# A change to a kernel

A Trainium2 kernel in raw Bass. Each change is traced through the code before it is run; then its result is given, and at the end why.

## The inputs

From the reference program:

~~~python
kernel_name = 'mk_gnn_preln_d4_gnn_r8_64db58'
~~~

The reference program's inputs, by name, type and shape:

~~~text
x: float32 [12500, 128]
src: int32 [200000]
dst: int32 [200000]
edge_weight: float32 [200000]
node_vec1: float32 [12500, 1]
L0_gnn_W1: float32 [128, 256]
L0_gnn_b1: float32 [256]
L0_gnn_W2: float32 [256, 128]
L0_gnn_b2: float32 [128]
L1_gnn_W: float32 [128, 128]
L1_gnn_b: float32 [128]
L2_gnn_W: float32 [128, 128]
L2_gnn_b: float32 [128]
L3_gnn_Wf: float32 [256, 1]
L3_gnn_bf: float32 [1]
L3_gnn_f_gamma: float32 [1]
L3_gnn_f_beta: float32 [1]
L3_gnn_Wg: float32 [4, 256, 32]
L3_gnn_bg: float32 [4, 32]
L3_gnn_g_gamma: float32 [4, 32]
L3_gnn_g_beta: float32 [4, 32]
L3_gnn_n_gamma: float32 [128]
L3_gnn_n_beta: float32 [128]
~~~

## The kernel

This version passes the check below. Parts that the changes do not touch are left out, as marked.

~~~python
from contextlib import ExitStack
import concourse.bass as bass
import concourse.mybir as mybir
P = 128
F = 128
GT = 8
SLOTS = 4 * GT
READY_STEP = 4
RGROUPS = 8
LEAD = 4
Z_RGROUPS = 4
Z_LEAD = 2
# ... lines 13 to 15 left out
HALF = 16
BODY = 2 * HALF
CW = 7
ACW = F + 2
ZW = ACW + 1
# ... lines 21 to 29 left out
class Steps:
    def __init__(self, eng, sem, start, per_round):
        self.eng, self.sem, self.start, self.n, self.per_round = eng, sem, start, 0, per_round
    def __call__(self, ins):
        self.n += 1
        ins.then_inc(self.sem, 1)
        self.eng.wait_ge(self.sem, self.start + self.n)
    def end(self):
        assert self.n == self.per_round, self.n
def gnn_kernel(nc, x, src, dst, edge_weight, node_vec1, L0_W1, L0_b1, L0_W2, L0_b2, L1_W, L1_b, L2_W, L2_b,
# ... lines 40 to 42 left out
    DVE, PE = mybir.EngineType.DVE, mybir.EngineType.PE
    N, E = x.shape[0], src.shape[0]
# ... lines 45 to 47 left out
    NW = -(-N // P)
# ... lines 49 to 59 left out
    CHUNKS = NW // CW
# ... lines 61 to 75 left out
    CC = CW * F
    SCW = F + 1
    ctx = ExitStack()
    with ctx:
        def sb(name, shape, dt=f32):
            return ctx.enter_context(nc.sbuf_tensor(name, shape, dt))
        def sem(name):
            return ctx.enter_context(nc.semaphore(name))
# ... lines 84 to 92 left out
        xs = sb("xs", [P, NW, F])
        acc = sb("acc", [P, NW + 1, ACW])
# ... lines 95 to 102 left out
        work_flat = sb("work", [P, 2 * HALF * P])
# ... lines 104 to 109 left out
        ident = sb("ident", [P, P])
        ones = sb("ones", [P, P])
# ... lines 112 to 115 left out
        is_node = sb("is_node", [P, NW])
# ... lines 117 to 134 left out
        wide = sb("wide", [P, 4, SCW])
        eps_ln = sb("eps_ln", [P, 1])
        small = sb("small", [P, 14, NW + 1])
# ... lines 138 to 141 left out
        bank = [psum[:, b, :] for b in range(8)]
        sums_flat, weights_flat = (psum[:, b:b + ACC_BANKS, :].rearrange("p b f -> p (b f)") for b in (0, ACC_BANKS))
        psum_slots = psum[:].rearrange("p b (k f) -> p (b k) f", f=F)
        s_onehot = sem("onehot_built")
        s_prod = sem("product_done")
        s_added = sem("product_added")
        s_tick = sem("tick")
        def dyn(ap, start, n):
            return ap[:, bass.ds(start, n)]
        def windows(ap, w, n=1):
            return ap[:, bass.ds(w, n), 0:F]
        def node_rows(tab, c):
            return tab[bass.ds(c * CW * P, CW * P), :].rearrange("(w p) f -> p w f", p=P)
        def over_f(ap, n=CW):
            return ap.unsqueeze(2).to_broadcast([P, n, F])
        def over_w(ap, n=CW):
            return ap.unsqueeze(1).to_broadcast([P, n, F])
        def chunk(ap):
            return ap.rearrange("p (w f) -> p w f", f=F)
        def skewed(eng, *phases, n=CHUNKS):
            lag = max(l for l, _ in phases)
            begin = lag + 2 + lag % 2
            rounds = (n - begin) // 2
            def straight(steps):
                for t in steps:
                    for l, phase in phases:
                        if 0 <= t - l < n:
                            phase(t - l, (t - l) % 2, (t - l) // 2)
            straight(range(begin))
            with eng.Fori(0, rounds) as i:
                for b in range(2):
                    for l, phase in phases:
                        k = begin + b - l
                        phase(2 * i + k, k % 2, i + k // 2)
            straight(range(begin + 2 * rounds, n + lag))
        def after(eng, *waits):
            for s, v in waits:
                if not (isinstance(v, int) and v <= 0):
                    eng.wait_ge(s, v)
        def gate(eng, *waits):
            after(eng, *waits)
            eng.sem_inc(s_tick, 1)
        s_const, s_pad, s_rows, s_last, s_weights, s_x, s_src, s_srcf, s_srct, s_srck = (sem(n) for n in (
            "const", "pad", "rows_copied", "last_loaded", "weights", "x_loaded", "src_loaded", "src_float", "src_transposed",
            "src_kept"))
        found_in = [sem(f"found{h}") for h in range(2)]
        got_in = [[sem(f"got_{k}{h}") for h in range(2)] for k in ("dst", "weight")]
        s_lastb, s_lastc, s_dve, s_cnt, s_pe, s_wrows = (sem(n) for n in (
            "last_wide", "last_kept", "setup_dve", "rooted", "setup_pe", "weights_copied"))
        s_cmp, s_idx, s_conv, s_low, s_in, s_ptr, s_item = (sem(n) for n in (
            "tiles_before", "tile_numbers", "tile_dst_float", "edges_before", "edges_before_summed", "row_pointers", "item_tiles"))
        s_tabs, s_tabt, s_tabk, s_win, s_act = (sem(n) for n in (
            "item_numbers", "item_numbers_transposed", "item_numbers_kept", "item_numbers_in", "setup_act"))
        s_dlrow, s_tr, s_kept, s_dlkept = (sem(n) for n in ("dl_row", "transposed", "weights_kept", "dl_kept"))
        s_dlout = [sem(f"dl_out{h}") for h in range(2)]
# ... lines 197 to 240 left out
        with nc.Block() as block:
            @block.gpsimd
            def _(pool):
# ... lines 244 to 248 left out
                nc.gpsimd.memset(xs[:, NW - 1, :], 0.0).then_inc(s_pad, 1)
# ... lines 250 to 288 left out
            def _(sp):
# ... lines 290 to 305 left out
                else:
                    sp.sem_inc(s_src, 16)
# ... lines 308 to 326 left out
            def _(act):
# ... lines 328 to 344 left out
                for to, of in loads:
                    act.dma_start(to, of).then_inc(s_weights, 16)
                act.wait_ge(s_rows, 4 * 16)
                act.dma_start(xs[:, 0:NW - 1, :], x[0:(NW - 1) * P, :].rearrange("(w p) f -> p w f", p=P)).then_inc(s_x, 16)
                act.dma_start(xs[0:TAIL, NW - 1, :], x[(NW - 1) * P:N, :]).then_inc(s_x, 16)
# ... lines 350 to 364 left out
                nc.scalar.activation(deg_r, deg, ACT.Sqrt).then_inc(s_cnt, 1)
# ... lines 366 to 373 left out
                def keep_weights(g, h, _):
                    gate(act, (s_tr, g + 1))
                    nc.scalar.copy(dyn(ew_tab, g * P, P), bank[0][:, 0:P]).then_inc(s_kept, 1)
# ... lines 377 to 380 left out
            def _(dve):
# ... lines 382 to 394 left out
                def count_tiles(c, h, _):
                    for k in range(CW):
                        w = c * CW + k
                        gate(dve, (s_cmp, w - 1))
                        nc.vector.tensor_scalar(junk16[(h * CW + k) % 2], last_b, dyn(node_id, w, 1), 0.0, ALU.is_lt, ALU.add,
                                                accum_out=dyn(tile_cnt, w, 1)).then_inc(s_cmp, 1)
                    gate(dve, (s_cmp, c * CW + CW))
                    nc.vector.tensor_scalar(tile_idx[:, h * CW:(h + 1) * CW], dyn(tile_cnt, c * CW, CW), 0.0, None, ALU.add).then_inc(s_idx, 1)
                def count_edges(c, h, _):
                    dve.wait_ge(s_conv, c + 1)
                    nc.vector.tensor_tensor(lower[:, h], found[:, h],
                                            dyn(node_id, c * CW, CW).unsqueeze(2).to_broadcast([P, CW, F]), ALU.is_lt).then_inc(s_low, 1)
                    dve.wait_ge(s_low, c + 1)
                    nc.vector.tensor_reduce(in_tile[:, h * CW:(h + 1) * CW], lower[:, h], AX.X, ALU.add).then_inc(s_in, 1)
                    dve.wait_ge(s_in, c + 1)
                    nc.vector.scalar_tensor_tensor(dyn(row_ptr, c * CW, CW), dyn(tile_cnt, c * CW, CW), float(P),
                                                   in_tile[:, h * CW:(h + 1) * CW], ALU.mult, ALU.add).then_inc(s_ptr, 1)
                skewed(dve, (2, count_edges), (0, count_tiles))
                dve.wait_ge(s_ptr, CHUNKS)
# ... lines 414 to 446 left out
                def keep_dl(g, h, _):
                    gate(dve, (s_tr, g + 1))
                    nc.vector.tensor_scalar(dyn(dl_tab, g * P, P), bank[1][:, 0:P], 0.0, None, ALU.add).then_inc(s_dlkept, 1)
                def find_dl(g, h, g2):
                    after(dve, (s_dlout[h], 16 * g2))
                    dve.wait_ge(got_in[0][h], 16 * g2 + 16)
                    nc.vector.tensor_scalar(dl_row[h], got[h][:, 0, :].bitcast(i32), dyn(item_w128, g, 1), None,
                                            ALU.subtract).then_inc(s_dlrow, 1)
                def stage_tiles(g, h, _):
                    after(dve, (s_tr, g - 1))
                    nc.vector.tensor_scalar(tcol[:, h:h + 1], dyn(item_t, g, 1), 0, None, ALU.add).then_inc(s_item, 1)
# ... lines 458 to 462 left out
            def _(pe):
                pe.wait_ge(s_const, 1)
                pe.wait_ge(s_lastc, 1)
                for c in range(0, TROWS, 512):
                    n = min(512, TROWS - c)
                    nc.tensor.matmul(bank[c // 512][:, 0:n], ones[0:1, :], last_f[:, c:c + n], start=True, stop=True).then_inc(s_lastb, 1)
                pe.wait_ge(s_weights, 16 * 17)
                nc.tensor.transpose(bank[6][:, 0:F], wload[:, 0, :], ident[:])
                nc.tensor.transpose(bank[6][:, F:2 * F], wload[:, 1, :], ident[:]).then_inc(s_pe, 1)
# ... lines 472 to 487 left out
                def transpose_group(g, h, g2):
# ... lines 489 to 492 left out
                    nc.tensor.transpose(bank[0][:, 0:P], got[h][:, 1, :], ident[:]).then_inc(s_tr, 1)
                skewed(pe, (0, transpose_group), n=IG)
        PSPLIT = [(0, 4), (4, CW)]
        buffers = [b[:, k * CC:(k + 1) * CC] for b in (work_flat, ring_flat, onehot_flat, zbuf_flat) for k in range(4)]
        def one_window(ap, w):
            return windows(ap, w).rearrange("p w f -> p (w f)")
        class LayerNorm:
            s_stats, s_mv, s_root, s_inv, s_r, s_rb, s_relu = (sem(f"norm_{k}") for k in (
# ... lines 501 to 504 left out
            def variance(self, dve, c, h):
                for k in range(CW):
                    last = nc.vector.bn_stats(stats[:, k, :], one_window(xs, c * CW + k))
                last.then_inc(self.s_stats, 1)
# ... lines 509 to 512 left out
            def root(self, act, c, h):
                act.wait_ge(self.s_mv, self.base + c + 1)
                nc.scalar.activation(self.std[h], mv[:, h, :, 1], ACT.Sqrt, bias=eps_ln[:]).then_inc(self.s_root, 1)
            def factors(self, dve, c, h):
                r, b = self.r[h], self.b[h]
                after(dve, (self.s_relu, self.base + c - 1))
                dve.wait_ge(self.s_root, self.base + c + 1)
                nc.vector.reciprocal(r, self.std[h]).then_inc(self.s_inv, 1)
                dve.wait_ge(self.s_inv, self.base + c + 1)
                nc.vector.tensor_tensor(r, r, dyn(self.scale, c * CW, CW), ALU.mult).then_inc(self.s_r, 1)
                dve.wait_ge(self.s_r, self.base + c + 1)
                nc.vector.scalar_tensor_tensor(b, mv[:, h, :, 0], -1.0, r, ALU.mult, ALU.mult).then_inc(self.s_rb, 1)
            def relu(self, act, c, h):
                gate(act, (self.s_rb, self.base + c + 1))
                for k in range(CW):
                    last = nc.scalar.activation(self.to(c, h, k), one_window(xs, c * CW + k), ACT.Relu,
                                                bias=self.b[h][:, k:k + 1], scale=self.r[h][:, k:k + 1])
# ... lines 530 to 532 left out
        def to_acc(c, h, k):
# ... lines 534 to 549 left out
        s_stored = sem("table_stored")
        s_stored_of = [sem(f"table_stored{h}") for h in range(2)]
        def store_tables(sp, before, ready):
            with sp.Fori(0, CHUNKS) as c:
                gate(sp, ready(c))
                sp.dma_start(node_rows(table, c), windows(acc, c * CW, CW)).then_inc(s_stored, 16)
            sp.wait_ge(s_stored, 16 * CHUNKS * (before + 1))
        gathered = [sem(f"gathered{k}") for k in range(RGROUPS)]
        s_landed = [sem(f"rows_landed{no}") for no in range(PASSES)]
        s_free = [sem(f"rows_free{no}") for no in range(PASSES)]
# ... lines 560 to 574 left out
        def relay_rows(sp, no, groups, lead, s_done, done0):
            def landed(g):
                sp.wait_ge(gathered[g % RGROUPS], landed_count(no, g))
                sp.sem_inc(s_landed[no], 1)
            for g in range(lead):
                landed(g)
            for g in range(TGROUPS):
                if g + lead < TGROUPS:
                    landed(g + lead)
                if g + groups < TGROUPS:
# ... lines 585 to 587 left out
                    sp.sem_inc(s_free[no], 1)
# ... lines 589 to 602 left out
        s_cleared, s_evicted = (sem(n) for n in ("banks_cleared", "windows_evicted"))
        s_open = [sem(f"windows_open{no}") for no in range(4)]
# ... lines 605 to 610 left out
        def pass_over_edges(no, weighted, count_weights):
            items0 = no * NI
            with nc.Block() as block:
# ... lines 614 to 631 left out
                def _(act):
                    def fill(g):
                        sums, held = acc_group(g)
                        last = nc.scalar.copy(held, sums)
                        if count_weights:
                            sums, held = weight_group(g)
# ... lines 638 to 642 left out
                    for g in range(GROUPS):
# ... lines 644 to 646 left out
                        sums, held = acc_group(g)
                        last = nc.scalar.copy(sums, held)
                        if count_weights:
                            sums, held = weight_group(g)
# ... lines 651 to 678 left out
        s_mask, s_b2 = (sem(n) for n in ("ln0_mask", "ln0_bias"))
        ln = LayerNorm(0, deg_r, to_acc)
        with nc.Block() as block:
            @block.vector
            def _(dve):
                nc.vector.tensor_tensor(deg_r, dinv[:], is_node[:], ALU.mult).then_inc(s_mask, 1)
                dve.wait_ge(s_mask, 1)
                def variance(c, h, _):
                    dve.sem_inc(s_tick, 1)
# ... lines 688 to 699 left out
            def _(sp):
                for k, b in enumerate((L0_b2, L1_b, L2_b)):
                    sp.dma_start(wide[:, k, 0:F], b.partition_broadcast(P)).then_inc(s_b2, 16)
# ... lines 703 to 705 left out
        s_v, s_y, s_tr, s_kept, s_hid, s_h1, s_lin, s_rows, s_root = (sem(n) for n in (
# ... lines 707 to 710 left out
        with nc.Block() as block:
            @block.gpsimd
            def _(pool):
                def scale(c, h, _):
                    gate(pool, (s_tr, c - 1))
                    nc.gpsimd.tensor_tensor(chunk(y[h]), windows(acc, c * CW, CW), over_f(dyn(dinv, c * CW, CW)), ALU.mult).then_inc(s_y, 1)
                skewed(pool, (0, scale))
            @block.vector
            def _(dve):
                step = Steps(dve, s_v, 0, 4)
                step(nc.vector.tensor_scalar(deg, acc[:, 0:NW, F], TINY, None, ALU.max))
                dve.wait_ge(s_root, 1)
# ... lines 723 to 755 left out
            def _(act):
                act.wait_ge(s_v, 1)
                nc.scalar.activation(deg_r, deg, ACT.Sqrt).then_inc(s_root, 1)
# ... lines 759 to 773 left out
        s_y, s_x, s_tot, s_zero = (sem(n) for n in ("l1_scaled", "l1_x", "l1_total", "l1_zero"))
        h_out, zeros, y = buffers[0:2], buffers[2], buffers[4:6]
        ln = LayerNorm(1, is_node, lambda c, h, k: h_out[h][:, k * F:(k + 1) * F])
        with nc.Block() as block:
            @block.vector
            def _(dve):
                def add_conv(c, h, _):
                    gate(dve, (s_y, c + 1))
                    xc = windows(xs, c * CW, CW)
                    nc.vector.tensor_tensor(xc, xc, chunk(y[h]), ALU.add).then_inc(s_x, 1)
# ... lines 784 to 786 left out
                skewed(dve, (1, lambda c, h, _: ln.factors(dve, c, h)), (0, add_conv), (0, variance))
                dve.wait_ge(s_tot, CHUNKS + 1)
                nc.vector.tensor_copy(wide[:, 0, 0:F], bank[0][:, 0:F])
            @block.scalar
            def _(act):
                def relu(c, h, c2):
                    after(act, (s_tot, c - 1), (s_stored_of[h], 16 * c2))
                    ln.relu(act, c, h)
                def clear(c, h, _):
                    gate(act, (s_y, c + 1))
                    nc.scalar.copy(windows(acc, c * CW, CW), chunk(zeros))
                act.wait_ge(s_zero, 1)
                skewed(act, (1, relu), (0, clear), (0, lambda c, h, _: ln.root(act, c, h)))
            @block.gpsimd
            def _(pool):
                nc.gpsimd.memset(zeros, 0.0).then_inc(s_zero, 1)
                def scale(c, h, _):
                    gate(pool, (s_x, c - 1))
                    nc.gpsimd.tensor_tensor(chunk(y[h]), windows(acc, c * CW, CW), over_f(dyn(dinv, c * CW, CW)), ALU.mult).then_inc(s_y, 1)
                def add_bias(c, h, _):
                    gate(pool, ln.done(c))
                    nc.gpsimd.tensor_tensor(windows(xs, c * CW, CW), windows(xs, c * CW, CW), over_w(wide[:, 1, 0:F]), ALU.add)
                skewed(pool, (0, scale), (3, add_bias))
            @block.tensor
            def _(pe):
                pe.wait_ge(s_zero, 1)
                nc.tensor.matmul(bank[0][:, 0:F], ones[:], zeros[:, 0:F], start=True, stop=False, skip_group_check=True)
                def total(c, h, _):
                    after(pe, ln.done(c))
                    for k in range(CW):
                        last = nc.tensor.matmul(bank[0][:, 0:F], ones[:], h_out[h][:, k * F:(k + 1) * F],
                                                start=False, stop=False, skip_group_check=True)
                    last.then_inc(s_tot, 1)
                skewed(pe, (0, total))
                nc.tensor.matmul(bank[0][:, 0:F], ones[:], zeros[:, 0:F], start=False, stop=True, skip_group_check=True).then_inc(s_tot, 1)
            @block.sync
            def _(sp):
                def store(c, h, _):
                    gate(sp, ln.done(c))
                    sp.dma_start(node_rows(table, c), chunk(h_out[h])).then_inc(s_stored_of[h], 16)
                skewed(sp, (0, store))
                for h in range(2):
                    sp.wait_ge(s_stored_of[h], 16 * (CHUNKS // 2))
        pass_over_edges(2, weighted=False, count_weights=False)
        s_y, s_sq, s_sum, s_norm, s_max, s_rn, s_tr, s_kept, s_lin, s_x, s_mask = (sem(n) for n in (
            "l2_difference", "l2_square", "l2_squares_summed", "l2_norm", "l2_norm_guarded", "l2_inverse_norm",
            "l2_transposed", "l2_kept", "l2_linear", "l2_x", "l2_mask"))
        y, squares, y_t = buffers[0:2], buffers[4:6], buffers[8:10]
        sumsq, norm, rnorm = ([small[:, k, h * CW:(h + 1) * CW] for h in range(2)] for k in range(3, 6))
        ln = LayerNorm(2, deg_r, to_acc)
        with nc.Block() as block:
            @block.gpsimd
            def _(pool):
                def difference(c, h, _):
                    gate(pool, (s_sq, c - 1), (s_tr, c - 1))
                    nc.gpsimd.tensor_tensor(chunk(y[h]), over_w(wide[:, 0, 0:F]), windows(acc, c * CW, CW), ALU.subtract).then_inc(s_y, 1)
                def add_bias(c, h, _):
                    gate(pool, ln.done(c))
                    nc.gpsimd.tensor_tensor(windows(xs, c * CW, CW), windows(xs, c * CW, CW), over_w(wide[:, 2, 0:F]), ALU.add)
                skewed(pool, (0, difference), (4, add_bias))
            @block.vector
            def _(dve):
                nc.vector.tensor_tensor(deg_r, dinv2[:], is_node[:], ALU.mult).then_inc(s_mask, 1)
                dve.wait_ge(s_mask, 1)
                def sum_squares(c, h, _):
                    dve.wait_ge(s_sq, c + 1)
                    nc.vector.tensor_reduce(sumsq[h], chunk(squares[h]), AX.X, ALU.add).then_inc(s_sum, 1)
                def inverse_norm(c, h, _):
# ... lines 855 to 857 left out
                    nc.vector.reciprocal(rnorm[h], norm[h]).then_inc(s_rn, 1)
                def add_linear(c, h, _):
                    gate(dve, (s_rn, c + 1), (s_lin, c + 1))
                    for b, (k0, k1) in enumerate(PSPLIT):
                        for k in range(k0, k1):
                            xw = one_window(xs, c * CW + k)
                            last = nc.vector.scalar_tensor_tensor(xw, bank[2 + b][:, (k - k0) * F:(k - k0 + 1) * F],
                                                                  rnorm[h][:, k:k + 1], xw, ALU.mult, ALU.add)
# ... lines 866 to 869 left out
                skewed(dve, (1, sum_squares), (3, lambda c, h, _: ln.factors(dve, c, h)), (2, inverse_norm), (2, add_linear), (2, variance))
            @block.tensor
            def _(pe):
                def transpose(c, h, _):
                    after(pe, (s_y, c + 1), (s_kept, c))
                    transpose_chunk(y[h], s_tr)
                def linear(c, h, _):
                    after(pe, (s_kept, c + 1), (s_x, c))
                    linear_chunk(y_t[h], w_l1[:], s_lin)
                skewed(pe, (0, transpose), (1, linear))
            @block.scalar
            def _(act):
                def square(c, h, _):
                    gate(act, (s_y, c + 1), (s_sum, c - 1))
                    nc.scalar.activation(squares[h], y[h], ACT.Square).then_inc(s_sq, 1)
                def norm_root(c, h, _):
                    gate(act, (s_sum, c + 1), (s_rn, c - 1))
                    nc.scalar.activation(norm[h], sumsq[h], ACT.Sqrt).then_inc(s_norm, 1)
# ... lines 888 to 890 left out
                skewed(act, (3, lambda c, h, _: ln.root(act, c, h)), (2, norm_root), (0, square), (0, keep),
# ... lines 892 to 896 left out
        s_y, s_tr, s_kept, s_lin, s_x, s_htr, s_hkept, s_proj, s_kept1, s_kept2, s_added_h = (sem(n) for n in (
            "l3_agg_scaled", "l3_transposed", "l3_kept", "l3_linear", "l3_x", "l3_h_transposed", "l3_h_kept", "l3_projected",
            "l3_first_kept", "l3_rest_kept", "l3_h_added"))
        y, y_t, h_out, h_t = (buffers[k:k + 2] for k in (0, 2, 8, 10))
        pstage = [ring_flat[:, h * CW * ACW:(h + 1) * CW * ACW].rearrange("p (w f) -> p w f", f=ACW) for h in range(2)]
        ZSPLIT = [(k, min(k + 2, CW)) for k in range(0, CW, 2)]
# ... lines 903 to 906 left out
        def projections(b, part):
            k0, k1 = ZSPLIT[b]
            return z_banks[b][:, 0:2 * F * (k1 - k0)].rearrange("p (w a f) -> p w a f", a=2, f=F)[:, :, part, :]
        ln = LayerNorm(3, is_node, lambda c, h, k: h_out[h][:, k * F:(k + 1) * F])
        with nc.Block() as block:
            @block.gpsimd
            def _(pool):
                def scale(c, h, _):
                    gate(pool, (s_tr, c - 1))
                    nc.gpsimd.tensor_tensor(chunk(y[h]), windows(acc, c * CW, CW), over_f(dyn(dinv2, c * CW, CW)), ALU.mult).then_inc(s_y, 1)
                def add_h(c, h, _):
                    gate(pool, ln.done(c))
                    nc.gpsimd.tensor_tensor(windows(xs, c * CW, CW), windows(xs, c * CW, CW), chunk(h_out[h]), ALU.add).then_inc(s_added_h, 1)
                skewed(pool, (0, scale), (3, add_h))
            @block.vector
            def _(dve):
                def keep_projections(c, h, c2):
                    gate(dve, (s_proj, c + 1), (s_stored_of[h], 16 * (CHUNKS // 2) + 16 * c2))
                    for b in range(2, 4):
                        k0, k1 = ZSPLIT[b]
                        nc.vector.tensor_copy(pstage[h][:, k0:k1, 0:F], projections(b, 0))
                        nc.vector.tensor_scalar(windows(acc, c * CW + k0, k1 - k0), projections(b, 1), 0.0, None, ALU.add)
                    nc.vector.tensor_copy(pstage[h][:, :, F], scores[:, :, 0])
                    nc.vector.tensor_scalar(acc[:, bass.ds(c * CW, CW), F], scores[:, :, 1], 0.0, None, ALU.add).then_inc(s_kept2, 1)
                def add_linear(c, h, _):
                    gate(dve, (s_lin, c + 1))
                    for b, (k0, k1) in enumerate(PSPLIT):
                        v = windows(xs, c * CW + k0, k1 - k0)
                        last = nc.vector.tensor_tensor(v, v, chunk(bank[2 + b][:, 0:(k1 - k0) * F]), ALU.add)
# ... lines 936 to 939 left out
                skewed(dve, (2, lambda c, h, _: ln.factors(dve, c, h)), (1, add_linear), (1, variance), (4, keep_projections))
            @block.tensor
            def _(pe):
                def transpose(c, h, _):
                    after(pe, (s_y, c + 1), (s_kept, c), (s_hkept, c - 3))
                    transpose_chunk(y[h], s_tr)
                def linear(c, h, _):
                    after(pe, (s_kept, c + 1), (s_x, c))
                    linear_chunk(y_t[h], w_l2[:], s_lin)
                def transpose_h(c, h, _):
                    ahead = min(c + 4, CHUNKS) if isinstance(c, int) else c + 4
                    after(pe, ln.done(c), (s_hkept, c), (s_kept, ahead))
                    transpose_chunk(h_out[h], s_htr)
                def project(c, h, _):
                    after(pe, (s_hkept, c + 1), (s_kept1, c), (s_kept2, c))
                    for b, (k0, k1) in enumerate(ZSPLIT):
                        for k in range(k0, k1):
                            of_t = h_t[h][:, k * F:(k + 1) * F]
                            nc.tensor.matmul(z_banks[b][:, (k - k0) * 2 * F:(k - k0 + 1) * 2 * F], of_t, w_z[:, :, 0:F], start=True, stop=True)
                            last = nc.tensor.matmul(scores[:, k, :], of_t, w_z[:, :, F], start=True, stop=True)
                    last.then_inc(s_proj, 1)
                skewed(pe, (0, transpose), (1, linear), (3, transpose_h), (4, project))
            @block.scalar
            def _(act):
# ... lines 964 to 966 left out
                def relu(c, h, _):
                    after(act, (s_htr, c - 1), (s_added_h, c - 1))
# ... lines 969 to 972 left out
                def keep_projections(c, h, c2):
                    gate(act, (s_proj, c + 1), (s_stored_of[h], 16 * (CHUNKS // 2) + 16 * c2))
                    for b in range(2):
                        k0, k1 = ZSPLIT[b]
                        nc.scalar.copy(pstage[h][:, k0:k1, 0:F], projections(b, 0))
                        nc.scalar.copy(windows(acc, c * CW + k0, k1 - k0), projections(b, 1))
                    nc.scalar.copy(pstage[h][:, :, SCW], dyn(node_w, c * CW, CW)).then_inc(s_kept1, 1)
                skewed(act, (2, lambda c, h, _: ln.root(act, c, h)), (0, keep), (3, keep_h), (2, relu), (4, keep_projections))
            @block.sync
            def _(sp):
# ... lines 983 to 985 left out
                skewed(sp, (0, store))
                for h in range(2):
                    sp.wait_ge(s_stored_of[h], 16 * CHUNKS)
        s_dl, s_compared, s_masked, s_in, s_gram, s_gram0, s_ones = (sem(n) for n in (
            "z_dst", "z_dst_compared", "z_masks", "z_in_window", "z_gram", "z_gram_cleared", "z_ones"))
        s_zout = [sem(f"z_out{h}") for h in range(2)]
        s_scores = sem("z_scores")
# ... lines 993 to 995 left out
        dl_wide = work_flat[:].rearrange("p (h e) -> p h e", h=2)
        gram = bank[7][:, 0:ZW]
# ... lines 998 to 1002 left out
        with nc.Block() as block:
# ... lines 1004 to 1010 left out
            def _(dve):
                def compare(q, j):
# ... lines 1013 to 1018 left out
                    if j == 0:
                        dve.wait_ge(s_in, q + 1)
                        nc.vector.scalar_tensor_tensor(in_win[:, q % 2, :], d, float(P), low, ALU.is_lt, ALU.mult).then_inc(s_masked, 1)
                nc.vector.memset(zbuf[:, :, :, ACW], 1.0).then_inc(s_ones, 1)
                for j in range(PARTS):
                    compare(0, j)
                for q in range(HALVES):
# ... lines 1026 to 1029 left out
                    if q >= 2:
                        dve.wait_ge(s_zout[h], 16 * (q // 2))
                        dve.wait_ge(s_scores, q - 1)
                        dve.wait_ge(s_gram, (q - 1) * HALF)
                    for u in range(HALF):
# ... lines 1035 to 1038 left out
                        nc.vector.scalar_tensor_tensor(zbuf[:, h, u, 0:ACW], dyn(ring_flat, slots[u], ACW), in_win[:, h, u:u + 1],
                                                       bank[n % Z_BANKS][:, 0:ACW], ALU.mult, ALU.add).then_inc(s_added, 1)
# ... lines 1041 to 1043 left out
            def _(pe):
                nc.tensor.matmul(gram, zero_row[:, 0:P], zero_row[:, 0:ZW], start=True, stop=False, skip_group_check=True).then_inc(s_gram0, 1)
                pe.wait_ge(s_ones, 1)
                def multiply(n):
                    h, u = n // HALF % 2, n % HALF
                    pe.wait_ge(s_added, PSLOTS + n + 1)
                    nc.tensor.matmul(gram, zbuf[:, h, u, 0:F], zbuf[:, h, u, :], start=False, stop=n == NI - 1,
                                     skip_group_check=True).then_inc(s_gram, 1)
                for q in range(HALVES):
                    at = pair_values(pe, WIN, q, (NW - 1) * ACW)
                    for u in range(HALF):
# ... lines 1055 to 1059 left out
                        nc.tensor.matmul(bank[n % Z_BANKS][:, 0:ACW], onehot_t[:, q % 2, u * P:(u + 1) * P],
                                         dyn(acc_flat, at[u], ACW), start=True, stop=True).then_inc(s_prod, 1)
# ... lines 1062 to 1066 left out
            def _(act):
# ... lines 1068 to 1073 left out
                for q in range(HALVES):
# ... lines 1075 to 1082 left out
                    nc.scalar.copy(weight_tab[:, q * HALF:(q + 1) * HALF], zbuf[:, h, :, SCW]).then_inc(s_scores, 1)
# ... lines 1084 to 1086 left out
        s_v, s_root, s_wide, s_silu, s_exp, s_sums = (sem(n) for n in ("bn_steps", "bn_root", "bn_wide", "bn_silu", "bn_exp", "bn_sums"))
        mean, var, scale_r, shift_r = (rows[:, k, :] for k in (RT0, RT1, RT2, RT3))
        z_stats = bank[5]
        scores_sq = work_flat[:, 0:NI]
        diagonal = work_flat[:, NI:NI + P]
        z_col, s_col, sq_col = (work_flat[:, NI + P + k:NI + P + k + 1] for k in range(3))
        with nc.Block() as block:
            @block.vector
            def _(dve):
                nc.vector.tensor_tensor(diagonal, gram[:, 0:P], ident[:], ALU.mult)
                nc.vector.tensor_copy(z_col, gram[:, ACW:ZW])
                step = Steps(dve, s_v, 0, 17)
                step(nc.vector.tensor_reduce(s_col, score_tab, AX.X, ALU.add))
                step(nc.vector.tensor_tensor(scores_sq, score_tab, score_tab, ALU.mult))
                step(nc.vector.tensor_reduce(sq_col, scores_sq, AX.X, ALU.add))
                dve.wait_ge(s_sums, 1)
                step(nc.vector.tensor_scalar(mean, z_stats[0:1, 0:SCW], 1.0 / E, None, ALU.mult))
                step(nc.vector.tensor_scalar(var, z_stats[0:1, SCW:2 * SCW], 1.0 / E, None, ALU.mult))
                step(nc.vector.tensor_tensor(scale_r, mean, mean, ALU.mult))
                step(nc.vector.tensor_tensor(var, var, scale_r, ALU.subtract))
                step(nc.vector.tensor_scalar(var, var, 0.0, None, ALU.max))
                dve.wait_ge(s_root, 1)
                step(nc.vector.reciprocal(var, var))
                step(nc.vector.tensor_tensor(scale_r, var, rows[:, GAMMA, :], ALU.mult))
                step(nc.vector.tensor_tensor(mean, mean, rows[:, BGF, :], ALU.add))
                step(nc.vector.tensor_tensor(shift_r, rows[:, BGF, :], mean, ALU.subtract))
                step(nc.vector.tensor_tensor(shift_r, shift_r, scale_r, ALU.mult))
                step(nc.vector.tensor_tensor(shift_r, shift_r, rows[:, BETA, :], ALU.add))
                dve.wait_ge(s_wide, 1)
                step(nc.vector.tensor_copy(wide[:, 0:2, :], bank[6][:, 0:2 * SCW].rearrange("p (a f) -> p a f", a=2)))
                step(nc.vector.tensor_scalar(score_tab, score_tab, wide[:, 0, F:SCW], wide[:, 1, F:SCW], ALU.mult, ALU.add))
                nc.vector.memset(acc[:, 0:NW // 2, 0:SCW], 0.0)
                for b in (ring, zbuf[:].rearrange("p h u f -> p (h u) f")):
                    nc.vector.memset(b[:, :, F:SCW], 1.0)
                dve.wait_ge(s_exp, 1)
                step(nc.vector.scalar_tensor_tensor(weight_tab[:], score_tab, HUGE, weight_tab[:], ALU.min, ALU.mult))
                step.end()
            @block.gpsimd
            def _(pool):
                nc.gpsimd.memset(acc[:, NW // 2:NW + 1, 0:SCW], 0.0)
            @block.scalar
            def _(act):
                act.wait_ge(s_v, 8)
                nc.scalar.activation(var, var, ACT.Sqrt, bias=eps_ln[0:1, :]).then_inc(s_root, 1)
                act.wait_ge(s_v, 16)
# ... lines 1132 to 1135 left out
            def _(pe):
                pe.wait_ge(s_v, 3)
                nc.tensor.matmul(z_stats[0:1, 0:F], z_col, ident[:], start=True, stop=True, skip_group_check=True)
                nc.tensor.matmul(z_stats[0:1, F:SCW], ones[:, 0:1], s_col, start=True, stop=True, skip_group_check=True)
                nc.tensor.matmul(z_stats[0:1, SCW:SCW + F], ones[:, 0:1], diagonal, start=True, stop=True, skip_group_check=True)
                nc.tensor.matmul(z_stats[0:1, SCW + F:2 * SCW], ones[:, 0:1], sq_col, start=True, stop=True, skip_group_check=True).then_inc(s_sums, 1)
                pe.wait_ge(s_v, 14)
                nc.tensor.matmul(bank[6][:, 0:2 * SCW], ones[0:1, :], rows[:, RT2:RT3 + 1, :].rearrange("p a f -> p (a f)"),
                                 start=True, stop=True).then_inc(s_wide, 1)
        s_z = [sem(f"msg_z{h}") for h in range(2)]
        s_scaled, s_bn, s_bn2, s_msg = (sem(n) for n in ("msg_scaled", "msg_bn", "msg_bn_rest", "msg_ready"))
# ... lines 1147 to 1149 left out
        z_in = work_flat[:].rearrange("p (h u f) -> p h u f", h=2, f=F)
        msg = [b[:, h * HALF:(h + 1) * HALF, :] for b in (ring[:], zbuf[:].rearrange("p h u f -> p (h u) f")) for h in range(2)]
        MROUNDS = HALVES // 4
        assert MROUNDS * 4 == HALVES
        BY_POOL = 14
        SHIFT_AT = 10
        oh0 = (no - 1) * HALVES
        with nc.Block() as block:
            @block.sync
            def _(sp):
                def load_z(h, q):
                    sp.dma_start(z_in[:, h], zrows[bass.ds(q, 1), :, :].rearrange("o p (u f) -> p (o u) f", f=F)).then_inc(s_z[h], 16)
                load_z(0, 0)
                load_z(1, 1)
                with sp.Fori(0, ROUNDS - 1) as i:
                    for h in range(2):
                        gate(sp, (s_scaled, 2 * i + h + 1))
                        load_z(h, 2 * i + h + 2)
            @block.gpsimd
            def _(pool):
                with pool.Fori(0, MROUNDS) as i:
                    for b in range(4):
                        q = 4 * i + b
                        gate(pool, (s_added, PSLOTS + added0 - 4 * HALF + (q + 1) * HALF))
                        pool.wait_ge(s_z[b % 2], 32 * i + 16 * (b // 2) + 16)
                        nc.gpsimd.tensor_tensor(msg[b][:, :, 0:F], z_in[:, b % 2], over_w(wide[:, 0, 0:F], HALF), ALU.mult).then_inc(s_scaled, 1)
                        pool.wait_ge(s_scaled, q + 1)
                        some = msg[b][:, 0:BY_POOL, 0:F]
                        nc.gpsimd.tensor_tensor(some, some, over_w(wide[:, 1, 0:F], BY_POOL), ALU.add).then_inc(s_bn, 1)
            @block.scalar
            def _(act):
                with act.Fori(0, MROUNDS) as i:
                    for b in range(4):
                        q = 4 * i + b
                        gate(act, (s_bn, q + 1), (s_bn2, q + 1))
                        nc.scalar.activation(msg[b][:, :, 0:F], msg[b][:, :, 0:F], ACT.Silu).then_inc(s_msg, 1)
            @block.vector
            def _(dve):
                def matrix(h, q, u):
                    col = q * HALF + u
                    ins = nc.vector.tensor_scalar(onehot[:, h * HALF + u, :], iota_col[:], dyn(dl_tab, col, 1),
                                                  dyn(weight_tab, col, 1), ALU.is_equal, ALU.mult)
                    if u in (HALF // 2 - 1, HALF - 1):
                        ins.then_inc(s_onehot, 1)
                def shift_rest(b, q):
                    dve.wait_ge(s_scaled, q + 1)
                    rest = msg[b][:, BY_POOL:HALF, 0:F]
                    nc.vector.tensor_tensor(rest, rest, over_w(wide[:, 1, 0:F], HALF - BY_POOL), ALU.add).then_inc(s_bn2, 1)
                def step(i, b, ahead):
                    q = 4 * i + b
                    h = b % 2
                    at = item_windows(dve, q)
                    for u in range(HALF):
                        if ahead == 2 and u == SHIFT_AT:
                            shift_rest((b + 2) % 4, q + 2)
                        if ahead >= 1:
                            matrix(1 - h, q + 1, u)
                        n = q * HALF + u
                        dve.wait_ge(s_prod, items0 + n + 1)
                        dve.wait_ge(s_added, PSLOTS + added0 + n)
                        a = acc_flat[:, bass.ds(at[u], SCW)]
                        nc.vector.tensor_tensor(a, a, bank[u % PSLOTS][:, 0:SCW], ALU.add).then_inc(s_added, 1)
                for u in range(HALF):
                    matrix(0, 0, u)
                for q in range(2):
                    shift_rest(q, q)
                with dve.Fori(0, MROUNDS - 1) as i:
                    for b in range(4):
                        step(i, b, 2)
                for b in range(4):
                    step(MROUNDS - 1, b, min(2, 3 - b))
            @block.tensor
            def _(pe):
                with pe.Fori(0, MROUNDS) as i:
                    for b in range(4):
                        q = 4 * i + b
                        pe.wait_ge(s_msg, q + 1)
                        for u in range(HALF):
                            if u in (0, HALF // 2):
                                pe.wait_ge(s_onehot, oh0 + 2 * q + 1 + u // (HALF // 2))
# ... lines 1230 to 1324 stand in the diff
                sp.wait_ge(s_wide, 32)
                sp.wait_ge(s_out, 16 * (CHUNKS + 1))
_INS = ["x", "src", "dst", "edge_weight", "node_vec1", "L0_gnn_W1", "L0_gnn_b1", "L0_gnn_W2", "L0_gnn_b2", "L1_gnn_W", "L1_gnn_b",
        "L2_gnn_W", "L2_gnn_b", "L3_gnn_Wf", "L3_gnn_bf", "L3_gnn_f_gamma", "L3_gnn_f_beta", "L3_gnn_Wg", "L3_gnn_bg",
        "L3_gnn_g_gamma", "L3_gnn_g_beta", "L3_gnn_n_gamma", "L3_gnn_n_beta"]
def kernel(**inputs):
    import numpy as np
    import concourse.bacc as bacc
    from concourse.bass_utils import run_bass_kernel_spmd
    nc = bacc.Bacc("TRN2", target_bir_lowering=False, num_devices=1)
    arrays, args = {}, []
    for name in _INS:
        a = np.ascontiguousarray(inputs[name])
        arrays[f"in_{name}"] = a
        args.append(nc.dram_tensor(f"in_{name}", a.shape, mybir.dt.from_np(a.dtype), kind="ExternalInput").ap())
    out = nc.dram_tensor("out", arrays["in_x"].shape, mybir.dt.float32, kind="ExternalOutput").ap()
    gnn_kernel(nc, *args, out)
    r = run_bass_kernel_spmd(nc, [arrays], core_ids=[0])
    return r.results[0]["out"]
~~~

## The check

Each version is built for the chip and then run in the instruction-level simulator with its race detector on. The run must end, and the outputs must be finite and agree with the reference within bounds. A version can fail by a data race, a semaphore race, a deadlock, NaN or inf, wrong values, a read of memory that it has not written, or a refusal by the build. The simulator fills memory that was never written with NaN and refuses most reads of bytes that still belong to an earlier tile.

## Change 1, to the kernel above

~~~diff
--- before.py
+++ after.py
@@ -1230,95 +1230,89 @@
                             pe.wait_ge(s_added, added0 + q * HALF + u + 1)
                             nc.tensor.matmul(bank[u % PSLOTS][:, 0:SCW], onehot[:, b % 2 * HALF + u, :], msg[b][:, u, 0:SCW],
                                              start=True, stop=True).then_inc(s_prod, 1)
-        s_v, s_h, s_tot, s_cen, s_sq, s_root, s_wide, s_zero, s_beta, s_scaled, s_y, s_y2, s_out = (sem(n) for n in (
-            "end_steps", "end_h", "end_total", "end_centred", "end_square", "end_root", "end_wide", "end_zero", "end_beta",
-            "end_scaled", "end_y", "end_y_rest", "end_out"))
-        no_sums = buffers[2][:, 0:F]
-        squares = buffers[0:2]
-        den, inv = small[:, 0, 0:NW], small[:, 1, 0:NW]
-        mean, factor, gamma, beta = (wide[:, k, 0:F] for k in range(4))
-        BY_DVE = 4
+        s_v, s_ones, s_h, s_gram, s_stats, s_root, s_wide, s_shift, s_shifted, s_scaled, s_out = (sem(n) for n in (
+            "end_steps", "end_ones", "end_h", "end_gram", "end_stats", "end_root", "end_wide", "end_shift", "end_x_shifted",
+            "end_scaled", "end_out"))
+        s_y = sem("end_y")
+        den, inv, h_col = small[:, 0, 0:NW], small[:, 1, 0:NW], small[:, 2, 0:1]
+        mean, var, gamma, beta = (wide[:, k, 0:F] for k in range(4))
+        gram = bank[0][:, 0:SCW]
+        sums = bank[1][:, 0:2 * F]
+        factor = bank[2][:, 0:F]
+        stats_in = work_flat[:, 0:2 * F]
+        mean_sq = work_flat[:, 2 * F:3 * F]
+        shift_row = work_flat[:, 3 * F:4 * F]
+        scaled = [[bank[4 + 2 * h + b][:, 0:(k1 - k0) * F] for b, (k0, k1) in enumerate(PSPLIT)] for h in range(2)]
         with nc.Block() as block:
             @block.vector
             def _(dve):
                 step = Steps(dve, s_v, 0, 2)
                 step(nc.vector.tensor_tensor(den, acc[:, 0:NW, F], no_edges[:], ALU.add))
+                nc.vector.memset(acc[:, 0:NW, F], 1.0).then_inc(s_ones, 1)
                 step(nc.vector.reciprocal(inv, den))
                 step.end()
-                dve.sem_inc(s_tick, 1)
-                with dve.Fori(0, CHUNKS) as c:
+                for c in range(CHUNKS):
                     hc = windows(acc, c * CW, CW)
-                    nc.vector.tensor_tensor(hc, hc, over_f(dyn(inv, c * CW, CW)), ALU.mult).then_inc(s_h, 1)
-                step = Steps(dve, s_v, 2, 2)
-                dve.wait_ge(s_tot, CHUNKS + 1)
-                step(nc.vector.tensor_scalar(mean, bank[0][:, 0:F], 1.0 / N, None, ALU.mult))
-                with dve.Fori(0, CHUNKS - 1) as c:
-                    hc = windows(acc, c * CW, CW)
-                    nc.vector.tensor_tensor(hc, hc, over_w(mean), ALU.subtract).then_inc(s_cen, 1)
-                hc = acc[:, NW - CW:NW, 0:F]
-                step(nc.vector.tensor_tensor(hc, hc, over_w(mean), ALU.subtract))
+                    nc.vector.tensor_tensor(hc, hc, over_f(inv[:, c * CW:(c + 1) * CW]), ALU.mult).then_inc(s_h, 1)
+                step = Steps(dve, s_v, 2, 9)
+                dve.wait_ge(s_gram, 1)
+                nc.vector.tensor_tensor(stats_in[:, 0:F], gram[:, 0:F], ident[:], ALU.mult)
+                step(nc.vector.tensor_copy(h_col, gram[:, F:SCW]))
+                step(nc.vector.tensor_scalar(stats_in[:, F:2 * F], ident[:], h_col, None, ALU.mult))
+                dve.wait_ge(s_stats, 1)
+                nc.vector.tensor_scalar(var, sums[:, 0:F], 1.0 / N, None, ALU.mult)
+                step(nc.vector.tensor_scalar(mean, sums[:, F:2 * F], 1.0 / N, None, ALU.mult))
+                step(nc.vector.tensor_tensor(mean_sq, mean, mean, ALU.mult))
+                step(nc.vector.tensor_tensor(var, var, mean_sq, ALU.subtract))
+                step(nc.vector.tensor_scalar(var, var, 0.0, None, ALU.max))
+                dve.wait_ge(s_root, 1)
+                step(nc.vector.reciprocal(var, var))
+                dve.wait_ge(s_wide, 32)
+                step(nc.vector.tensor_tensor(factor, var, gamma, ALU.mult))
+                step(nc.vector.tensor_tensor(mean_sq, mean, factor, ALU.mult))
                 step.end()
-                nc.vector.tensor_scalar(acc[:, NW - 1, 0:F], acc[:, NW - 1, 0:F], is_node[:, NW - 1:NW], None, ALU.mult).then_inc(s_cen, 1)
-                step = Steps(dve, s_v, 4, 3)
-                dve.wait_ge(s_tot, 2 * CHUNKS + 2)
-                step(nc.vector.tensor_scalar(factor, bank[1][:, 0:F], 1.0 / N, None, ALU.mult))
-                dve.wait_ge(s_root, 1)
-                step(nc.vector.reciprocal(factor, factor))
-                dve.wait_ge(s_wide, 32)
-                step(nc.vector.tensor_tensor(factor, factor, gamma, ALU.mult))
-                step.end()
-                dve.wait_ge(s_beta, CHUNKS)
-                def scale(c, h, _):
-                    dve.sem_inc(s_tick, 1)
-                    hc = windows(acc, c * CW, CW)
-                    nc.vector.tensor_tensor(hc, hc, over_w(factor), ALU.mult).then_inc(s_scaled, 1)
-                def add(c, h, _):
-                    gate(dve, (s_scaled, c + 1))
-                    xc = windows(xs, c * CW, BY_DVE)
-                    nc.vector.tensor_tensor(xc, xc, windows(acc, c * CW, BY_DVE), ALU.add).then_inc(s_y, 1)
-                skewed(dve, (0, scale), (1, add))
+                nc.vector.tensor_tensor(shift_row, beta, mean_sq, ALU.subtract).then_inc(s_shift, 1)
+                for c in range(CHUNKS):
+                    h = c % 2
+                    if c >= 2:
+                        dve.wait_ge(s_y, c - 1)
+                    for b, (k0, k1) in enumerate(PSPLIT):
+                        last = nc.vector.tensor_tensor(chunk(scaled[h][b]), windows(acc, c * CW + k0, k1 - k0), over_w(factor, k1 - k0), ALU.mult)
+                    last.then_inc(s_scaled, 1)
+                    dve.wait_ge(s_scaled, c + 1)
+                    dve.wait_ge(s_shifted, c + 1)
+                    for b, (k0, k1) in enumerate(PSPLIT):
+                        xc = windows(xs, c * CW + k0, k1 - k0)
+                        last = nc.vector.tensor_tensor(xc, xc, chunk(scaled[h][b]), ALU.add)
+                    last.then_inc(s_y, 1)
             @block.gpsimd
             def _(pool):
-                nc.gpsimd.memset(no_sums, 0.0).then_inc(s_zero, 1)
-                pool.wait_ge(s_wide, 32)
-                with pool.Fori(0, CHUNKS) as c:
+                pool.wait_ge(s_shift, 1)
+                for c in range(CHUNKS):
                     xc = windows(xs, c * CW, CW)
-                    nc.gpsimd.tensor_tensor(xc, xc, over_w(beta), ALU.add).then_inc(s_beta, 1)
-                pool.wait_ge(s_beta, CHUNKS)
-                with pool.Fori(0, CHUNKS) as c:
-                    gate(pool, (s_scaled, c + 1))
-                    xc = windows(xs, c * CW + BY_DVE, CW - BY_DVE)
-                    nc.gpsimd.tensor_tensor(xc, xc, windows(acc, c * CW + BY_DVE, CW - BY_DVE), ALU.add).then_inc(s_y2, 1)
+                    nc.gpsimd.tensor_tensor(xc, xc, over_w(shift_row), ALU.add).then_inc(s_shifted, 1)
             @block.scalar
             def _(act):
-                def square(c, h, _):
-                    gate(act, (s_cen, c + 1), (s_tot, CHUNKS + c))
-                    nc.scalar.activation(chunk(squares[h]), windows(acc, c * CW, CW), ACT.Square).then_inc(s_sq, 1)
-                skewed(act, (0, square))
-                act.wait_ge(s_v, 5)
-                nc.scalar.activation(factor, factor, ACT.Sqrt, bias=eps_ln[:]).then_inc(s_root, 1)
+                act.wait_ge(s_v, 8)
+                nc.scalar.activation(var, var, ACT.Sqrt, bias=eps_ln[:]).then_inc(s_root, 1)
             @block.tensor
             def _(pe):
-                def add_up(b, of, s_ready):
-                    def part(c, h, _):
-                        after(pe, (s_ready, c + 1))
-                        for k in range(CW):
-                            last = nc.tensor.matmul(bank[b][:, 0:F], ones[:], of(c, h, k), start=False, stop=False, skip_group_check=True)
-                        last.then_inc(s_tot, 1)
-                    nc.tensor.matmul(bank[b][:, 0:F], ones[:], no_sums, start=True, stop=False, skip_group_check=True)
-                    skewed(pe, (0, part))
-                    nc.tensor.matmul(bank[b][:, 0:F], ones[:], no_sums, start=False, stop=True, skip_group_check=True).then_inc(s_tot, 1)
-                pe.wait_ge(s_zero, 1)
-                add_up(0, to_acc, s_h)
-                add_up(1, lambda c, h, k: squares[h][:, k * F:(k + 1) * F], s_sq)
+                pe.wait_ge(s_ones, 1)
+                for w in range(NW):
+                    if w % CW == 0:
+                        pe.wait_ge(s_h, w // CW + 1)
+                    last = nc.tensor.matmul(gram, acc[:, w, 0:F], acc[:, w, 0:SCW], start=w == 0, stop=w == NW - 1)
+                last.then_inc(s_gram, 1)
+                pe.wait_ge(s_v, 4)
+                nc.tensor.matmul(sums, ones[:], stats_in, start=True, stop=True).then_inc(s_stats, 1)
             @block.sync
             def _(sp):
                 for k, row in enumerate((n_gamma, n_beta)):
                     sp.dma_start(wide[:, 2 + k, 0:F], row.partition_broadcast(P)).then_inc(s_wide, 16)
-                with sp.Fori(0, CHUNKS - 1) as c:
-                    gate(sp, (s_y, c + 1), (s_y2, c + 1))
+                for c in range(CHUNKS - 1):
+                    sp.wait_ge(s_y, c + 1)
                     sp.dma_start(node_rows(out, c), windows(xs, c * CW, CW)).then_inc(s_out, 16)
-                after(sp, (s_y, CHUNKS), (s_y2, CHUNKS))
+                sp.wait_ge(s_y, CHUNKS)
                 w0 = NW - CW
                 sp.dma_start(out[w0 * P:(NW - 1) * P, :].rearrange("(w p) f -> p w f", p=P), xs[:, w0:NW - 1, :]).then_inc(s_out, 16)
                 sp.dma_start(out[(NW - 1) * P:N, :], xs[0:TAIL, NW - 1, :]).then_inc(s_out, 16)
~~~

### Trace

1. Hunks in order.
 - Names: semaphores are replaced (`s_ones`, `s_gram`, `s_stats`, `s_shift`, `s_shifted` are new; `s_cen`, `s_tot`, `s_sq`, `s_zero`, `s_beta`, `s_y2` go). `gram` is bank 0, `sums` bank 1, `factor` bank 2, `scaled` banks 4 to 7. `stats_in`, `mean_sq` and `shift_row` are slices of `work_flat`; `h_col` is `small[:, 2, 0:1]`.
 - Vector: a memset of column F of `acc`, static chunk loops, 2 + 9 steps, new statistics, scaling into PSUM and the residual add.
 - GpSimd: adds `shift_row` to all of `xs`. Scalar: one Sqrt on `var`. Tensor: NW gram matmuls and one sums matmul. Sync: static stores that wait on `s_y` alone.

2. Column F of `acc`. Is the denominator overwritten before it is read? `step(... den, acc[:, 0:NW, F], no_edges[:] ...)` waits for `s_v` >= 1 before the memset issues, so the read has finished. The memset increments `s_ones` once, and the tensor queue begins with `pe.wait_ge(s_ones, 1)`. The multiplies use `windows(...)`, columns 0:F, and do not touch column F. Closed by those two waits.

3. `inv` and the multiplies. The second step waits for `s_v` >= 2, so `inv` is complete. Chunk 0 touches windows 0 to 6 and increments `s_h` to 1; the last chunk brings it to CHUNKS. Tensor at w = 0 waits for 1, at w = 7 for 2, at w = NW-7 for CHUNKS. With CW = 7 and `NW = CHUNKS * CW` (the stores of `NW - CW` agree), every window is read after its multiply. One in-order vector queue makes all the `s_h` increments.

4. Gram operands. The stationary operand is `acc[:, w, 0:F]`, [128, 128]; the moving one is `acc[:, w, 0:SCW]`, [128, 129]. The output is 129 fp32 = 516 bytes in bank 0, below 2 KiB. `start` holds at w = 0 only and `stop` at NW-1 only, over the same region each time. Could dropping `skip_group_check` matter? The group is one static sequence over one output and no other group opens in bank 0 meanwhile. The preceding message matmuls into banks have `start=True, stop=True`, so no printed group is left open there. Every column is overwritten by the start matmul, as the Trainium skill on PSUM states for `first_mm`.

5. Meaning of gram: entry (f, f) is the sum of h squared, and column F is the sum of h times 1.0. Do padding rows spoil it, now that the `is_node` multiplication is gone? The old mean also summed raw h over all NW windows with divisor N, so the old result already required zero h in padding rows; the old mask was needed because centring made them -mean. The new form squares uncentred h, so zero rows add zero. Closed.

6. Statistics steps. After `s_gram` >= 1 comes the diagonal into `stats_in[:, 0:F]`, then: h_col 3, `ident` times h_col 4, mean 5, mean_sq 6, subtraction 7, max 8, reciprocal 9, factor 10, mean_sq 11. That is nine, so `Steps(dve, s_v, 2, 9)` and `step.end()` agree.
 - `pe.wait_ge(s_v, 4)` follows both halves of `stats_in`. The first half carries no increment of its own; the Trainium skill calls the vector queue strict FIFO and says a next vector operation does not start until the pipe empties, so the fourth step's completion covers the diagonal, two instructions before.
 - `act.wait_ge(s_v, 8)` is the max: right.
 - `var` from `sums` has no increment, but its first reader is two steps later, behind the completion of `mean`.

7. Sums matmul: `ones` [128,128] against `stats_in` [128, 256] gives 256 columns in bank 1. Each partition receives the sum over p: column f is gram[f,f], column F+f is h_col[f]. Vector waits for `s_stats` before reading. Do the two engines meet in a bank? While Tensor writes bank 0, Vector works in SBUF and then waits on `s_gram`; while Tensor writes bank 1, Vector is at the wait on `s_stats`. No collision.

8. `var` between Scalar and Vector: Sqrt is in place after 8, `dve.wait_ge(s_root, 1)` precedes the reciprocal. The argument is at least zero plus eps, so no NaN. `gamma` and `beta` arrive by two DMAs, and `s_wide` >= 32 requires both to complete in full; it is waited on before `gamma` and hence before `beta`.

9. Legality of PSUM operands. `factor` is an fp32 vector write into bank 2. `mean * factor` has one PSUM input. `acc * over_w(factor)` has one PSUM input and a PSUM output; `xc + scaled` one PSUM input. The limit of one PSUM tensor input holds. GpSimd reads only `xs` and `shift_row`, both SBUF. Sizes: 4*128 = 512 and 3*128 = 384 fp32, each within a bank; bank index 4+2h+b ranges 4 to 7.

10. Residual loop. c = 0: multiply into banks 4, 5; `s_scaled` 1; waits `s_scaled` >= 1 and `s_shifted` >= 1; add; `s_y` 1. c = 1 uses banks 6, 7. c = 2 waits `s_y` >= 1, so banks 4, 5 are free. The last chunk waits `s_y` >= CHUNKS-2, already raised. Only the second part increments; FIFO order covers the first.
 Does Vector read its own multiplied `acc` unordered? No wait on `s_h` stands on Vector, but `s_gram` needs Tensor past `s_h` >= CHUNKS, which orders all those writes.

11. GpSimd waits `s_shift` >= 1, issued after mean_sq's step and incremented by `shift_row` itself. Pool adds on chunk c precede Vector's add through `s_shifted` >= c+1; different chunks are disjoint. No cycle: Pool needs only `s_shift`, raised before Vector's loop.

12. Algebra: h*factor + x + beta - mean*factor equals the normalised value plus x. E[h²] - mean² in fp32 loses some digits; for averaged SiLU messages the mean and spread are of comparable size, so a visible loss is unlikely.

13. Reuse of memory: `work_flat` was `z_in`, whose DMAs the Pool consumed in the preceding block; the slices end at 512 of 4096 columns. `small[:, 2, 0:1]` is written after `den` has read `no_edges`, so even a shared row would be harmless. `wide[:, 0:2]` belonged to the earlier block.

14. Stores: CHUNKS-1 plus two gives CHUNKS+1, matching `16 * (CHUNKS + 1)`. Each waits on `s_y`, which follows both Pool's and Vector's writes; removed `s_y2` is covered because Vector now adds all seven windows.

15. The riskiest new access is Vector's reread of `acc` and the `stats_in` handover; `dve.wait_ge(s_gram, 1)` and `pe.wait_ge(s_v, 4)` close them. A numerical shortfall in the uncentred variance remains a small risk. The forecast is a pass.

Verdict before the run: it passes the check (chance of passing: 88 in 100).

### Result

The version passed the check. It also gave the right result on a Trainium2 chip.

## Why change 1 passed

A near version failed with a data race:

~~~text
RaceCondition: Single-core race (core 0)
READ(wide) without proper synchronization with prior op WRITE(wide) which is DVE instruction #13908, but this READ is only synchronized with DVE instructions through #13907.
Prior Instruction I-203185 : DVE TensorScalarPtr wait:S[end_steps]>=7 out=[dt.float32@wide_set+129:[[516, 128], [1, 128]]] in=[dt.float32@wide_set+129:[[516, 128], [1, 128]], 0] op0=AluOpType.max reverse0=False op1=AluOpType.bypass reverse1=False apply_transpose=False is_tensor_scalar_addr=False is_scalar_tensor_tensor=False is_tensor_tensor_scan=False negate_second_output=False  update:S[end_steps]++1
[cut]
~~~

From that version to this one:

~~~diff
--- before.py
+++ after.py
@@ -1294,5 +1294,5 @@
             @block.scalar
             def _(act):
-                act.wait_ge(s_v, 7)
+                act.wait_ge(s_v, 8)
                 nc.scalar.activation(var, var, ACT.Sqrt, bias=eps_ln[:]).then_inc(s_root, 1)
             @block.tensor
~~~

The easiest place to break was the in-place handover of `var` between two engines. Vector's steps run: 1 `den`, 2 `inv`, 3 `h_col`, 4 `ident` times `h_col`, 5 `mean`, 6 `mean_sq`, 7 the subtraction, 8 the max, 9 the reciprocal. Scalar then applies Sqrt to the same `var`, so it must wait for the max: `act.wait_ge(s_v, 8)`. The way back is closed by `dve.wait_ge(s_root, 1)` before the reciprocal.

The near version had `act.wait_ge(s_v, 7)`, which the subtraction already meets. Its message names that gap. The prior write is a `max` at `wide_set+129` (row 1 of `wide`, which is `var`), itself waiting for `end_steps` >= 7 and raising it by 1. The read of `wide` is synchronized only through DVE #13907, one instruction short of #13908. The message does not print the reader; it is likely the Sqrt, since the wait before it is the only line that differs.

The deciding rule comes from the code: the count waited for must be one that is reached only once the last writer has completed, here the one raised by the max. The message confirms it. Elsewhere, `s_gram`, `s_stats`, `s_shift` and `s_shifted` each order a producer before its reader.

The trace in hindsight. The forecast was right. Step 6 decided it: it counted the steps and matched 8 to the max, and step 8 added the return wait on `s_root`. Step 6 cites the flush between Vector operations, for the diagonal, without the page's warnings that a next operation that is not held starts earlier and that the flush alone does not make a same-engine read-after-write safe; here another Vector operation and completed steps stand between the diagonal's write and Tensor's read, and between `var`'s write and its read. Step 12 was a guess about the size of mean and spread, and step 5 inferred zero padding rows from the old version, not from the lines that make them. The simulator pass and the right chip result settle both for these inputs.

To carry over. When a statistics chain on one engine hands an in-place buffer to another engine through a step counter, recount the steps and check that the wait reaches the number raised by the last write to that buffer, not only the one before it.
